# A change to a kernel

A Trainium2 kernel in raw Bass for eight cores. Each change is traced through the code before it is run; then its result is given, and at the end why.

## The inputs

From the reference program:

~~~python
kernel_name = 'mk_hybrid_d1_jaxref_1024_9b812c'
~~~

The reference program's inputs, by name, type and shape, before any split over the cores:

~~~text
L0_attn_a_x: float32 [8, 4096, 1024]
L0_attn_a_Wq: float32 [1024, 1024]
L0_attn_a_bq: float32 [1024]
L0_attn_a_Wk: float32 [1024, 1024]
L0_attn_a_bk: float32 [1024]
L0_attn_a_Wv: float32 [1024, 1024]
L0_attn_a_bv: float32 [1024]
L0_attn_a_Wo: float32 [1024, 1024]
L0_attn_a_bo: float32 [1024]
L0_attn_b_Wq: float32 [1024, 1024]
L0_attn_b_Wk: float32 [1024, 192]
L0_attn_b_Wv: float32 [1024, 192]
L0_attn_b_key_decoder: float32 [32, 16, 3, 2]
L0_attn_b_value_decoder: float32 [16, 192, 64]
L0_attn_b_Wproj: float32 [1024, 1024]
L0_ffn_w1: float32 [1024, 4096]
L0_ffn_b1: float32 [4096]
L0_ffn_w2: float32 [4096, 1024]
L0_ffn_b2: float32 [1024]
~~~

## The kernel

This version passes the check below. Parts that the changes do not touch are left out, as marked.

~~~python
import numpy as np
import ml_dtypes
from contextlib import ExitStack
import concourse.bass as bass
import concourse.mybir as mybir
from concourse.bass_utils import run_bass_kernel_spmd
F32 = mybir.dt.float32
BF16 = mybir.dt.bfloat16
AF = mybir.ActivationFunctionType
ALU = mybir.AluOpType
BFNP = ml_dtypes.bfloat16
D = 1024
S = 4096
NT = 8
NC = 8
H = 16
HD = 64
# ... lines 18 to 31 left out
        E = stack.enter_context
# ... lines 33 to 68 left out
    def sem(self, name):
        if name not in self.sems:
            self.sems[name] = self.stack.enter_context(self.nc.semaphore(name))
        return self.sems[name]
    def wsem(self, i):
        return self.sem(f"w_loaded{i}")
def feat(dram, c0, width=512):
    return dram[:, c0:c0 + width].rearrange("(t p) s -> p t s", p=128)
def chunked(buf, width=512):
    return buf[:, :].rearrange("p (t s) -> p t s", s=width)
def stage_end(k):
    k.stage += 1
    done = k.sem("stage_done")
    nc = k.nc
    nc.tensor.drain().then_inc(done, 1)
    nc.scalar.drain().then_inc(done, 1)
    nc.vector.drain().then_inc(done, 1)
    nc.gpsimd.drain().then_inc(done, 1)
    nc.sync.drain().then_inc(done, 1)
    nc.tensor.wait_ge(done, 5 * k.stage)
    nc.scalar.wait_ge(done, 5 * k.stage)
    nc.vector.wait_ge(done, 5 * k.stage)
    nc.gpsimd.wait_ge(done, 5 * k.stage)
    nc.sync.wait_ge(done, 5 * k.stage)
# ... lines 93 to 101 left out
def load_w(k, i, dst, src):
    k.nc.gpsimd.dma_start(dst, src).then_inc(k.wsem(i), 16)
# ... lines 104 to 145 left out
def kv_pe(k, m):
# ... lines 147 to 156 left out
    def keys(j):
# ... lines 158 to 162 left out
        for half in range(2):
            hs = slice(half * 512, half * 512 + 512)
            for kt in range(NT):
                if j == 0 and half == 0:
                    t.wait_ge(k.wsem(kt), 16)
                t.matmul(pk[:, hs], k.xnt[kt][:, sl],
                         m["wA"][:, kt * D + half * 512:kt * D + half * 512 + 512],
                         start=(kt == 0), stop=False)
            if j == 0 and half == 0:
# ... lines 172 to 174 left out
    def product(c):
        t.wait_ge(k.sem("k_acted"), 8 * (c + 1))
        for tt in range(8):
            j = c * 8 + tt
            for half in range(2):
                ins = t.matmul(m["pks"][half * 32:half * 32 + 1, :], k.ones_c16[:, :],
                               m["kb"][j % NKB][:, half * 512:half * 512 + 512],
                               start=(j == 0), stop=(j == NJT - 1))
        ins.then_inc(k.sem("ks_full"), 1)
        for ft in range(NT):
            for dh in range(2):
# ... lines 186 to 188 left out
                for tt in range(8):
                    j = c * 8 + tt
                    ins = t.matmul(m["pg"][dh][:, :],
# ... lines 192 to 210 left out
    for dh in range(2):
        for et in range(NT):
# ... lines 213 to 215 left out
            pg = m["pg"][n % 2]
            for ft in range(NT):
                t.matmul(pg[:, :], m["wv"][:, ft * D + et * 128:ft * D + et * 128 + 128],
                         m["kb"][ft][:, dh * 512:dh * 512 + 512], start=(ft == 0), stop=False)
            t.matmul(pg[:, :], m["bv16"][:, et * 128:et * 128 + 128],
# ... lines 221 to 225 left out
    for dt in range(NT):
        for oh in range(2):
# ... lines 228 to 230 left out
            for et in range(NT):
                ins = t.matmul(m["pg"][n % 2][:, :], m["xn"][et][:, dt * 128:dt * 128 + 128],
# ... lines 233 to 235 left out
def kv_act(k, m):
    a = k.nc.scalar
    def rstd(j):
# ... lines 239 to 241 left out
        a.drain()
# ... lines 243 to 265 left out
        ins = a.activation(m["kb"][ft][:, :], m["G32"][ft][:, :], AF.Copy)
    ins.then_inc(k.sem("g16_set"), 1)
def kv_dve(k, m):
    v = k.nc.vector
    def stats(j):
# ... lines 271 to 275 left out
        v.drain()
# ... lines 277 to 279 left out
    def apply(j):
# ... lines 281 to 283 left out
        v.drain()
# ... lines 285 to 292 left out
    def add(c):
        for ft in range(NT):
            for dh in range(2):
# ... lines 296 to 298 left out
                if c == 0:
                    v.tensor_copy(m["G32"][ft][:, ds],
                                  m["pg"][dh][:, :]).then_inc(k.sem("g_added"), 1)
                else:
                    v.tensor_tensor(m["G32"][ft][:, ds], m["G32"][ft][:, ds], m["pg"][dh][:, :],
# ... lines 304 to 309 left out
    v.drain().then_inc(k.sem("ones_set"), 1)
# ... lines 311 to 324 left out
    for half in range(2):
        hs = slice(half * 512, half * 512 + 512)
        v.tensor_copy(m["r_ks"][:, hs], m["pks"][half * 32:half * 32 + 1, :])
        ins = v.tensor_single_scalar(m["r_ksz"][:, hs], m["pks"][half * 32:half * 32 + 1, :], 1e-6,
# ... lines 329 to 331 left out
    v.drain()
    for ft in range(0, NT, 2):
        ins = v.tensor_copy(m["kb"][ft][:, :], m["G32"][ft][:, :])
    ins.then_inc(k.sem("g16_set"), 1)
    for dh in range(2):
        for et in range(NT):
            n = dh * NT + et
            v.wait_ge(k.sem("kv_full"), n + 1)
            v.tensor_copy(m["xn"][et][:, dh * 512:dh * 512 + 512],
                          m["pg"][n % 2][:, :]).then_inc(k.sem("kv_copied"), 1)
    for dt in range(NT):
        for oh in range(2):
            n = dt * 2 + oh
            v.wait_ge(k.sem("m_full"), n + 1)
            v.tensor_copy(m["wv"][:, dt * D + oh * 512:dt * D + oh * 512 + 512],
                          m["pg"][n % 2][:, :]).then_inc(k.sem("m_copied"), 1)
# ... lines 348 to 350 left out
def kv(k, m):
    nc = k.nc
    with ExitStack() as pa:
        E = pa.enter_context
# ... lines 355 to 372 left out
        m["ppk"] = [E(nc.psum_tensor(f"ppk{i}", [128, 1024], F32)) for i in range(2)]
        m["ptr"] = E(nc.psum_tensor("ptr", [128, 1024], BF16))
        m["pg"] = [E(nc.psum_tensor(f"pg_{i}", [128, 512], F32)) for i in range(2)]
        m["pks"] = E(nc.psum_tensor("pks", [33, 512], F32))
# ... lines 377 to 382 left out
    stage_end(k)
def mln_pe(k, i, xs, xsq, pmean, psq, square, n):
    t = k.nc.tensor
    if i > 0:
        t.wait_ge(k.sem("fln_var"), i)
    t.wait_ge(k.sem(square), n)
    for f in range(NT):
        t.matmul(pmean[:, :], k.mean_w[:, :], xs[f], start=(f == 0), stop=(f == NT - 1))
    for f in range(NT):
        ins = t.matmul(psq[:, :], k.mean_w[:, :], xsq[:, f * 512:(f + 1) * 512],
                       start=(f == 0), stop=(f == NT - 1))
    ins.then_inc(k.sem("fln_sums"), 1)
def mln_stats_act(k, i, m):
    a = k.nc.scalar
    a.wait_ge(k.sem("fln_sums"), i + 1)
    if i % 8 > 0:
        a.wait_ge(k.sem("fln_done"), i)
    a.activation(m["mean"][:, :], m["pmean"][:, :], AF.Copy)
    a.activation(m["var"][:, :], m["pmean"][:, :], AF.Square).then_inc(k.sem("fln_mean"), 1)
def mln_rstd_act(k, i, m):
    a = k.nc.scalar
    a.wait_ge(k.sem("fln_var"), i + 1)
    a.activation(m["var"][:, :], m["var"][:, :], AF.Ln)
    a.drain()
    a.activation(m["rstd"][:, :], m["var"][:, :], AF.Exp, scale=-0.5).then_inc(k.sem("fln_rstd"), 1)
def mln_var_dve(k, i, m):
    v = k.nc.vector
    v.wait_ge(k.sem("fln_mean"), i + 1 - 8 * (i >= 16))
    v.scalar_tensor_tensor(m["var"][:, :], m["psq"][:, :], EPS, m["var"][:, :],
                           op0=ALU.add, op1=ALU.subtract).then_inc(k.sem("fln_var"), 1)
def mln_apply(v, k, m, xf, c0, f0, n):
    xo = k.xnt_all[:, :].rearrange("p (t s) -> p t s", s=S)[:, f0:f0 + n, c0:c0 + 512]
    v.tensor_tensor(xo, chunked(xf)[:, f0:f0 + n, :],
                    m["mean"][:, None, :].broadcast_to([128, n, 512]), ALU.subtract)
    v.drain()
    return v.tensor_tensor(xo, xo, m["rstd"][:, None, :].broadcast_to([128, n, 512]), ALU.mult)
def mln_piece_dve(k, i, m, xf, c0, f0, n):
    v = k.nc.vector
    if f0 == 0:
        v.wait_ge(k.sem("fln_rstd"), i + 1)
    ins = mln_apply(v, k, m, xf, c0, f0, n)
    if f0 + n == NT:
        ins.then_inc(k.sem("fln_done"), 1)
def mln_tiles(k, E, tag):
    nc = k.nc
    m = {n: E(nc.sbuf_tensor(f"{tag}_{n}", [128, 512], F32)) for n in ("mean", "var", "rstd")}
# ... lines 429 to 435 stand in the diff
    for ch in range(8):
        b = ch % 2
        if ch >= 2:
            q.wait_ge(k.sem(f"res_out{b}"), 16 * (ch // 2))
            q.wait_ge(k.sem("fln_done"), ch - 1)
        q.dma_start(chunked(m["xf"][b]), feat(k.xT, ch * 512)).then_inc(k.sem(f"res_in{b}"), 16)
        if ch > 0:
# ... lines 443 to 448 stand in the diff
    q.wait_ge(k.sem("res_out1"), 64)
def ctx_pe(k, m):
    t = k.nc.tensor
    def queries(ch, o0, o1):
        for ot in range(o0, o1):
            n = ch * NT + ot
            if n >= 3:
                t.wait_ge(k.sem("q_acted"), n - 2)
            for kt in range(NT):
                if n == 0:
                    t.wait_ge(k.wsem(kt), 32)
                ins = t.matmul(m["ppq"][n % 3][:, :],
                               m["wA"][:, kt * D + ot * 128:kt * D + ot * 128 + 128],
                               k.xnt[kt][:, ch * 512:ch * 512 + 512],
                               start=(kt == 0), stop=(kt == NT - 1))
            ins.then_inc(k.sem("q_full"), 1)
    def sums(ch):
        mln_pe(k, ch, [k.xnt[f][:, ch * 512:ch * 512 + 512] for f in range(NT)],
               m["xsq"], m["pmean"], m["psq"], "c_square", NT * (ch + 1))
    queries(0, 0, 8)
    for ch in range(8):
        if ch + 1 < 8:
            queries(ch + 1, 0, 3)
# ... lines 472 to 483 left out
        for ot in range(NT):
# ... lines 485 to 492 left out
def ctx_act(k, m):
    a = k.nc.scalar
    def queries(ch, o0, o1):
        for ot in range(o0, o1):
# ... lines 497 to 502 left out
            a.drain()
# ... lines 504 to 507 left out
    for ch in range(8):
# ... lines 509 to 522 left out
        a.drain()
        a.activation(m["rz"][:, :], m["rz"][:, :], AF.Exp, scale=-1.0).then_inc(k.sem("z_recip"), 1)
        for ot in range(NT):
            os_ = slice(ot * 512, ot * 512 + 512)
            a.wait_ge(k.sem("x1_summed"), ch * NT + ot + 1)
            a.activation(k.xnt[ot][:, ch * 512:ch * 512 + 512], m["xf"][ch % 2][:, os_], AF.Copy)
            a.activation(m["xsq"][:, os_], m["xf"][ch % 2][:, os_],
                         AF.Square).then_inc(k.sem("c_square"), 1)
def ctx_dve(k, m):
# ... lines 532 to 542 left out
    v.drain().then_inc(k.sem("bq_set"), 1)
    for ot in range(NT):
        query(0, ot)
    for ch in range(8):
        b = ch % 2
        for ot in range(NT):
# ... lines 549 to 552 left out
            if ot >= 4 and ch > 0:
                mln_piece_dve(k, ch - 1, m, m["xf"][1 - b], (ch - 1) * 512, ot - 4, 1)
        v.wait_ge(k.sem(f"res_in{b}"), 16 * (ch // 2 + 1))
        v.wait_ge(k.sem("z_recip"), ch + 1)
        for ot in range(NT):
# ... lines 558 to 560 left out
            v.tensor_tensor(m["ot"][n % 2][:, :], m["ppo"][n % 2][:, :], m["rz"][:, :],
                            ALU.mult).then_inc(k.sem("o_scaled"), 1)
            v.drain()
            v.scalar_tensor_tensor(m["xf"][b][:, osl], m["ot"][n % 2][:, :], m["boc"][:, ot:ot + 1],
                                   m["xf"][b][:, osl], op0=ALU.add,
                                   op1=ALU.add).then_inc(k.sem("x1_summed"), 1)
            if ch > 0 and ot % 2 == 0:
                mln_piece_dve(k, ch - 1, m, m["xf"][1 - b], (ch - 1) * 512, 4 + ot // 2, 1)
    mln_var_dve(k, 7, m)
    mln_piece_dve(k, 7, m, m["xf"][1], 7 * 512, 0, 8)
def ctx_pool(k, m):
    for b in range(8):
        k.nc.gpsimd.wait_ge(k.sem("x1_summed"), 7 * b + 2)
        cast_w2(k, b)
def ctx(k, m, ring):
    nc = k.nc
    with ExitStack() as pb:
        E = pb.enter_context
        m["qch"] = [E(nc.sbuf_tensor(f"qch{i}", [128, NT * 512], BF16)) for i in range(2)]
        m["xf"] = [E(nc.sbuf_tensor(f"p1_xf{i}", [128, NT * 512], F32)) for i in range(2)]
        m["xsq"] = E(nc.sbuf_tensor("p1_xsq", [128, NT * 512], BF16))
        m["u"] = [E(nc.sbuf_tensor(f"qu{i}", [128, 512], F32)) for i in range(2)]
        m["e"] = [E(nc.sbuf_tensor(f"qe{i}", [128, 512], BF16)) for i in range(2)]
        m["ot"] = [E(nc.sbuf_tensor(f"ot{i}", [128, 512], F32)) for i in range(2)]
        m["rz"] = E(nc.sbuf_tensor("p1_rz", [128, 512], F32))
        for n in ("bqc", "boc", "nbq", "bq1"):
            m[n] = E(nc.sbuf_tensor(f"p1_{n}", [128, NT], F32))
        m.update(mln_tiles(k, E, "p1"))
        m["ppq"] = [E(nc.psum_tensor(f"ppq{i}", [128, 512], F32)) for i in range(3)]
# ... lines 590 to 597 stand in the diff
def linear_attention(k, ring):
    nc = k.nc
    with ExitStack() as outer:
        E = outer.enter_context
        m = {
            "wA": E(nc.sbuf_tensor("wA", [128, NT * D], BF16)),
            "wv": E(nc.sbuf_tensor("wv", [128, NT * D], BF16)),
            "ksb": E(nc.sbuf_tensor("ksb", [128, NT * 128], BF16)),
        }
        kv(k, m)
# ... lines 608 to 613 stand in the diff
        self.i, self.m, self.xsq, self.square, self.stores = i, m, xsq, square, stores
def tail_over(eng, k, tail):
    eng.wait_ge(k.sem("fln_done"), tail.i + 1)
    for name, n in tail.stores.items():
        eng.wait_ge(k.sem(name), n)
def ring_start(k, ring, r):
    q = k.nc.sync
    if r == 0:
        q.wait_ge(k.sem("w1_cast"), 16 * 8)
    for n in range(NB):
        q.dma_start(ring[n][:, :], k.w1b[:, n * 4096:n * 4096 + 4096]
# ... lines 625 to 645 stand in the diff
    for C in range(4):
        n = r * 4 + C
        if C > 0:
            g.wait_ge(k.sem("ff_out"), 64 * n)
# ... lines 650 to 660 stand in the diff
def ff_pe(k, m, r, tail):
    t = k.nc.tensor
    pph, pyo, ring, h = m["pph"], m["pyo"], m["ring"], m["h"]
    def ln_sums(i):
        c0 = i * HALF
        t.wait_ge(k.sem("fln_cast"), i + 1)
        t.wait_ge(k.sem("fln_var"), 8 + i)
        for f in range(NT):
            t.matmul(m["pmean"][:, :], k.mean_w[:, :], k.xnt[f][:, c0:c0 + HALF],
                     start=(f == 0), stop=(f == NT - 1))
        t.wait_ge(k.sem("fln_square"), i + 1)
        for f in range(NT):
            ins = t.matmul(m["psq"][:, :], k.mean_w[:, :], m["xsq"][:, f * HALF:(f + 1) * HALF],
                           start=(f == 0), stop=(f == NT - 1))
        ins.then_inc(k.sem("fln_sums"), 1)
# ... lines 676 to 688 stand in the diff
                    ws = (jt % 4) * D + kt * 128
                    ins = t.matmul(pph[u % 3][:, :], w[:, ws:ws + 128],
                                   k.xnt[kt][:, c0:c0 + HALF],
                                   start=(kt == 0), stop=(kt == NT - 1))
                ins.then_inc(k.sem("pph_full"), 1)
# ... lines 694 to 723 stand in the diff
    def ln_rstd(i):
        a.wait_ge(k.sem("fln_var"), 8 + i + 1)
        a.activation(m["var"][:, :], m["var"][:, :], AF.Ln)
        a.drain()
        a.activation(m["rstd"][:, :], m["var"][:, :], AF.Exp,
                     scale=-0.5).then_inc(k.sem("fln_rstd"), 1)
    for C in range(4):
        for jt in range(NJ):
            if C == 0 and jt == 0:
                mln_stats_act(k, tail.i, tail.m)
            if C == 0 and jt == 1:
                mln_rstd_act(k, tail.i, tail.m)
# ... lines 736 to 757 stand in the diff
        c0 = i * HALF
        hs = (i % 2) * HALF
        for f in range(NT):
# ... lines 761 to 767 stand in the diff
        v.tensor_copy(m["mean"][:, :], m["pmean"][:, :])
        v.drain()
        v.tensor_tensor(m["rstd"][:, :], m["mean"][:, :], m["mean"][:, :], ALU.mult)
        v.drain()
        v.scalar_tensor_tensor(m["var"][:, :], m["psq"][:, :], EPS, m["rstd"][:, :],
                               op0=ALU.add, op1=ALU.subtract).then_inc(k.sem("fln_var"), 1)
        for f in range(NT):
# ... lines 775 to 780 stand in the diff
            ins = v.tensor_tensor(k.xnt[f][:, c0:c0 + HALF], k.xnt[f][:, c0:c0 + HALF],
# ... lines 782 to 803 stand in the diff
                                      offset=end - (NB - i) * 8192) for i in range(NB)]
def ff(k, r, src, dst, ring, tail):
    nc = k.nc
    with ExitStack() as p:
        E = p.enter_context
        m = {
            "ring": ring,
            "h": E(nc.sbuf_tensor(f"f{r}h", [128, NJ * 1024], BF16)),
            "xf": E(nc.sbuf_tensor(f"f{r}xf", [128, NT * 1024], F32)),
            "pmean": E(nc.psum_tensor(f"f{r}pmean", [128, 512], F32)),
            "psq": E(nc.psum_tensor(f"f{r}psq", [128, 512], F32)),
            "pph": [E(nc.psum_tensor(f"f{r}pph{i}", [128, 512], F32)) for i in range(3)],
            "pyo": [E(nc.psum_tensor(f"f{r}pyo{i}", [128, 512], F32)) for i in range(2)],
        }
        if r == 0:
            m["xsq"] = E(nc.sbuf_tensor("fxsq", [128, NT * HALF], BF16))
            m["mean"] = E(nc.sbuf_tensor("fmean", [128, HALF], F32))
            m["var"] = E(nc.sbuf_tensor("fvar", [128, HALF], F32))
            m["rstd"] = E(nc.sbuf_tensor("frstd", [128, HALF], F32))
        ff_sp(k, m, r)
        ff_pool(k, m, r, src, dst, tail)
# ... lines 825 to 831 stand in the diff
    return {
        "wz": k.at("wz", NT * 2 * VR, BF16, 0),
        "wqp": k.at("wqp", NT * D, BF16, wz),
        "kp": [k.at(f"kp{i}", D, BF16, wz + wqp + i * 2048) for i in range(2)],
        "kn": [k.at(f"kn{i}", D, BF16, wz + wqp + (2 + i) * 2048) for i in range(2)],
        "vdec": [k.at(f"vdec{i}", D, BF16, wz + wqp + (4 + i) * 2048) for i in range(2)],
    }
def zq_load_pool(k, m):
    g = k.nc.gpsimd
    g.wait_ge(k.sem("py_full"), 64)
    g.dma_start(m["wz"][:, :].rearrange("p (t c) -> p t c", c=2 * VR),
                k.di["Wz"][:, :].rearrange("(t p) c -> p t c", p=128)).then_inc(k.sem("wz_in"), 16)
    for h in range(2):
        hs = slice(h * 512, h * 512 + 512)
        g.dma_start(m["wqp"][:, :].rearrange("p (t c) -> p t c", c=D)[:, :, hs],
                    k.di["Wqb_perm"][:, hs].rearrange("(t p) c -> p t c", p=128)
                    ).then_inc(k.sem(f"wqp_in{h}"), 16)
    for i in range(2):
        rs = slice(i * 128, i * 128 + 128)
# ... lines 851 to 858 stand in the diff
def both(q, a, b, src, p, sem, cs=slice(0, S)):
    q.dma_start(a[:, cs], src[p * 128:p * 128 + 128, cs]).then_inc(sem, 16)
    for i in range(4):
        r = p * 128 + (i ^ 1) * 32
        q.dma_start(b[i * 32:i * 32 + 32, cs], src[r:r + 32, cs]).then_inc(sem, 16)
def first_columns_sp(k, m):
    q = k.nc.sync
    q.wait_ge(k.sem("k_out0"), 16)
    both(q, m["kA0"], m["kB0"], k.kraw, 0, k.sem("kraw_first0"), slice(0, 512))
    q.wait_ge(k.sem("q_out0"), 16)
    both(q, m["qA0"], m["qB0"], k.qraw, 0, k.sem("qraw_first0"), slice(0, 512))
    q.wait_ge(k.sem("v_out0"), 16)
    q.dma_start(m["vp0"][:, :], k.vscr[0:1, :, 0:4 * 192].rearrange("o p c -> p (o c)")
# ... lines 872 to 877 stand in the diff
        b = ch % 2
        q.wait_ge(k.sem("zq_dve"), ch * 7 + 3)
        q.wait_ge(k.sem("zq_act"), ch * 7 + 3)
        q.dma_start(feat(k.qraw, ch * 512), chunked(m["qst"][b])).then_inc(k.sem(f"q_out{b}"), 16)
        q.wait_ge(k.sem("zq_dve"), ch * 7 + 5)
        q.wait_ge(k.sem("zq_act"), ch * 7 + 5)
        q.dma_start(feat(k.kraw, ch * 512), chunked(m["kst"][b])).then_inc(k.sem(f"k_out{b}"), 16)
        q.wait_ge(k.sem("zq_dve"), ch * 7 + 7)
        q.wait_ge(k.sem("zq_act"), ch * 7 + 7)
        q.dma_start(k.vscr[:, :, ch * 768:ch * 768 + 768].rearrange("r p c -> p r c"),
                    m["vst"][b][:, :].rearrange("p (r c) -> p r c", c=768)
                    ).then_inc(k.sem(f"v_out{b}"), 16)
        if ch == 2:
            first_columns_sp(k, m)
    for b in range(2):
        q.wait_ge(k.sem(f"q_out{b}"), 64)
        q.wait_ge(k.sem(f"k_out{b}"), 64)
        q.wait_ge(k.sem(f"v_out{b}"), 64)
    q.wait_ge(k.sem("rope_in"), 32)
def zq_pe(k, m):
    t = k.nc.tensor
# ... lines 899 to 908 stand in the diff
            if i != 1:
                ps = group(ch * NG + i // 2)
            for kt in range(NT):
                ws = kt * 2 * VR + i * 128
                ins = t.matmul(ps[:, (i % 2) * 512:(i % 2) * 512 + 512], m["wz"][:, ws:ws + 128],
                               k.xnt[kt][:, cols], start=(kt == 0), stop=(kt == NT - 1))
            if i > 0:
                ins.then_inc(k.sem("zq_full"), 1)
        for ot in range(NT):
            if ch == 0 and ot % 4 == 0:
                t.wait_ge(k.sem(f"wqp_in{ot // 4}"), 16)
            if ot % 2 == 0:
                ps = group(ch * NG + 2 + ot // 2)
            for kt in range(NT):
                ws = kt * D + ot * 128
                ins = t.matmul(ps[:, (ot % 2) * 512:(ot % 2) * 512 + 512], m["wqp"][:, ws:ws + 128],
                               k.xnt[kt][:, cols], start=(kt == 0), stop=(kt == NT - 1))
            if ot % 2 == 1:
                ins.then_inc(k.sem("zq_full"), 1)
        if ch == 0:
            t.wait_ge(k.sem("b16_set"), 1)
        t.wait_ge(k.sem("zq_dve"), ch * 7 + 1)
        t.wait_ge(k.sem("zq_act"), ch * 7 + 1)
        for p in range(NT):
# ... lines 933 to 935 left out
            half = ps[:, (p % 2) * 512:(p % 2) * 512 + 512]
            t.matmul(half, m["b16"][0][:, ps_], zt[:, 0:512], start=True, stop=False)
            ins = t.matmul(half, m["b16"][1][:, ps_], zt[:, 512:1024], start=False, stop=True)
            if p % 2 == 1:
                ins.then_inc(k.sem("zq_full"), 1)
        for tt in range(4):
            ps = group(ch * NG + 10 + tt)
            for half in range(2):
                hs = slice(half * 512, half * 512 + 512)
                t.matmul(ps[:, hs], zt[:, 512 + tt * 128:512 + tt * 128 + 128],
                         m["vdec"][0][:, hs], start=True, stop=False)
                ins = t.matmul(ps[:, hs], zt[:, 1024 + tt * 128:1024 + tt * 128 + 128],
                               m["vdec"][1][:, hs], start=False, stop=True)
            ins.then_inc(k.sem("zq_full"), 1)
def zq_out(m, G):
    ch, i = divmod(G, NG)
    b = ch % 2
    ps = m["pg"][G % 4]
    if i == 0:
        return m["zt"][b][:, 0:1024], ps[:, :]
    if i == 1:
        return m["zt"][b][:, 1024:1536], ps[:, 0:512]
    if i < 6:
        return m["qst"][b][:, (i - 2) * 1024:(i - 1) * 1024], ps[:, :]
    if i < 10:
        return m["kst"][b][:, (i - 6) * 1024:(i - 5) * 1024], ps[:, :]
    tt = i - 10
    return (m["vst5"][b][:, :, tt, 0:3:2, :],
# ... lines 964 to 969 stand in the diff
            a.wait_ge(k.sem(("q_out", "k_out", "v_out")[i // 4] + str(ch % 2)), 16 * (ch // 2))
        if G == 11:
            a.wait_ge(k.sem("vones_set"), 1)
        out, src = zq_out(m, G)
        a.wait_ge(k.sem("zq_full"), G + 1)
# ... lines 975 to 980 stand in the diff
            v.wait_ge(k.sem(("q_out", "k_out", "v_out")[i // 4] + str(ch % 2)), 16 * (ch // 2))
        if G == 10:
            v.wait_ge(k.sem("vones_set"), 1)
        out, src = zq_out(m, G)
        v.wait_ge(k.sem("zq_full"), G + 1)
        v.tensor_copy(out, src).then_inc(k.sem("zq_dve"), 1)
        if G == 2:
            v.wait_ge(k.sem("dec_in"), 16 * 6)
            v.tensor_tensor(m["b16"][0][:, :], m["kp"][0][:, :], m["kn"][0][:, :], ALU.subtract)
            v.tensor_tensor(m["b16"][1][:, :], m["kp"][1][:, :], m["kn"][1][:, :],
                            ALU.subtract).then_inc(k.sem("b16_set"), 1)
def zq(k, m):
    nc = k.nc
    with ExitStack() as bb:
        E = bb.enter_context
        m["b16"] = [E(nc.sbuf_tensor(f"b16_{i}", [128, D], BF16)) for i in range(2)]
        m["zt"] = [E(nc.sbuf_tensor(f"zt{i}", [128, 3 * 512], BF16)) for i in range(2)]
        m["qst"] = [E(nc.sbuf_tensor(f"qst{i}", [128, NT * 512], BF16)) for i in range(2)]
# ... lines 999 to 1005 stand in the diff
        zq_act(k, m)
        zq_dve(k, m)
    stage_end(k)
TILES = [(c, t) for c in range(8) for t in range(4 * c + 4)]
NTL = len(TILES)
def first_col(c, t):
    return max(0, 128 * (t - 4 * c))
def masked(c, t):
    return t >= 4 * c
PARTS = [(0, 512), (512, 1536), (1536, S)]
def first_part(c):
    return 0 if c == 0 else 1 if c < 3 else 2
def attn_pe(k, m):
    t_ = k.nc.tensor
    def scores(g):
        p, i = divmod(g, NTL)
        c, t = TILES[i]
        c0 = first_col(c, t)
        ps, kr, qr = m["psc"][g % 2], m["kr"][p % 2], m["qr"][p % 2]
        tsl = slice(t * 128, t * 128 + 128)
        qs = slice(c * 512 + c0, c * 512 + 512)
        if t == 0 and p == 0:
            t_.wait_ge(k.sem("k_roped"), first_part(c) + 1)
# ... lines 1029 to 1034 left out
        t_.matmul(ps[:, c0:512], kr[0:64, tsl], qr[0:64, qs],
                  start=True, stop=True, tile_position=(0, 0))
        t_.matmul(ps[:, 512 + c0:1024], kr[64:128, tsl], qr[64:128, qs],
                  start=True, stop=True, tile_position=(64, 0)).then_inc(k.sem("s_full"), 1)
    def values(g):
        p, i = divmod(g, NTL)
# ... lines 1041 to 1044 left out
        c0 = first_col(c, t)
# ... lines 1046 to 1056 left out
        t_.matmul(pa[:, c0:512], vp[:, t * 192:t * 192 + 128], eb[:, c0:512],
                  start=(t == 0), stop=(t == 4 * c + 3))
        t_.matmul(pb[:, c0:512], vp[:, t * 192 + 64:t * 192 + 192], eb[:, 512 + c0:1024],
# ... lines 1060 to 1068 left out
def attn_act(k, m):
    a = k.nc.scalar
    for g in range(8 * NTL):
        c, t = TILES[g % NTL]
        c0 = first_col(c, t)
# ... lines 1074 to 1078 left out
        a.activation(eb[:, :, c0:512], ps[:, :, c0:512], AF.Exp,
                     scale=0.125).then_inc(k.sem("e_done"), 1)
def rope(v, dst, xa, xb, cosr, sinr, cs):
    v.tensor_tensor(xa[:, cs], xa[:, cs], cosr[:, cs], ALU.mult)
    v.tensor_tensor(xb[:, cs], xb[:, cs], sinr[:, cs], ALU.mult)
    v.drain()
    return v.tensor_tensor(dst[:, cs], xa[:, cs], xb[:, cs], ALU.add)
def attn_dve(k, m):
# ... lines 1087 to 1093 left out
    def finish(tail):
        p, c = divmod(tail, 8)
# ... lines 1096 to 1098 left out
        v.drain()
# ... lines 1100 to 1103 left out
        v.drain()
        v.reciprocal(den[:, :], den[:, :])
        v.drain()
# ... lines 1107 to 1109 left out
    for i, (c0, c1) in enumerate(PARTS):
        n = "0" if i == 0 else ""
        cs = slice(c0, c1)
# ... lines 1113 to 1118 left out
    for tail in range(64):
        finish(tail)
        p, c = divmod(tail, 8)
# ... lines 1122 to 1127 left out
def proj_first_sp(k, m):
# ... lines 1129 to 1131 left out
    q.dma_start(chunked(m["xf0"]), feat(k.scr2, 0)).then_inc(k.sem("p_res_in0"), 16)
    for ch in range(2):
        q.wait_ge(k.sem(f"y_out{ch}"), 16 * 29)
        q.dma_start(chunked(m["yb"][ch]), feat(k.yscr, ch * 512)).then_inc(k.sem(f"yb_in{ch}"), 16)
def attn_sp(k, m):
    q = k.nc.sync
    def values(p, sem, t0=0, t1=32):
# ... lines 1139 to 1141 left out
    for i, (c0, c1) in enumerate(PARTS):
        if i > 0:
            both(q, m["kA"], m["kB"], k.kraw, 0, k.sem(f"kraw_first{i}"), slice(c0, c1))
            both(q, m["qA"], m["qB"], k.qraw, 0, k.sem(f"qraw_first{i}"), slice(c0, c1))
# ... lines 1146 to 1154 left out
    for tail in range(64):
        p, c = divmod(tail, 8)
# ... lines 1157 to 1172 left out
def attn_pool(k, m):
    g = k.nc.gpsimd
    for n in range(8 * NTL):
        p, i = divmod(n, NTL)
        c, t = TILES[i]
        if p == 1 and t == 0:
            load_w(k, c, m["wpr"][c][:, :], k.di["Wproj"][c * 128:(c + 1) * 128, :])
        if masked(c, t):
            c0 = first_col(c, t)
            eb = m["expb"][n % 4][:, :].rearrange("p (h s) -> p h s", h=2)[:, :, c0:c0 + 128]
            g.wait_ge(k.sem("e_done"), n + 1)
            g.affine_select(eb, eb, [[0, 2], [1, 128]], ALU.is_ge, 0.0, base=0,
                            channel_multiplier=-1).then_inc(k.sem("masked"), 1)
def attn(k, m):
    nc = k.nc
    with ExitStack() as rp:
        E = rp.enter_context
        m["kr"] = [E(nc.sbuf_tensor(f"kr{i}", [128, S], BF16)) for i in range(2)]
        m["qr"] = [E(nc.sbuf_tensor(f"qr{i}", [128, S], BF16)) for i in range(2)]
        m["vp"] = [E(nc.sbuf_tensor(f"vp{i}", [128, 32 * 192], BF16)) for i in range(2)]
        m["expb"] = [E(nc.sbuf_tensor(f"expb{i}", [128, 1024], BF16)) for i in range(4)]
        m["den"] = E(nc.sbuf_tensor("den", [128, 512], F32))
        m["yf"] = E(nc.sbuf_tensor("yf", [128, 512], F32))
        m["yst"] = [E(nc.sbuf_tensor(f"yst{i}", [128, 512], BF16)) for i in range(2)]
        m["psc"] = [E(nc.psum_tensor(f"psc{i}", [128, 1024], F32)) for i in range(2)]
        m["pys"] = [[E(nc.psum_tensor(f"py{s_}{h_}", [128, 512], F32)) for h_ in range(2)]
                    for s_ in range(2)]
        attn_pe(k, m)
        attn_act(k, m)
        attn_dve(k, m)
# ... lines 1203 to 1209 stand in the diff
        q.dma_start(chunked(m["yb"][ch % 2]), feat(k.yscr, ch * 512)).then_inc(k.sem(f"yb_in{ch % 2}"), 16)
    def load_x(ch):
        b = ch % 3
        if ch >= 3:
            q.wait_ge(k.sem(f"x3_out{b}"), 16 * (ch // 3))
            q.wait_ge(k.sem("fln_done"), 16 + ch - 2)
        q.dma_start(chunked(m["xf"][b]), feat(k.scr2, ch * 512)).then_inc(k.sem(f"p_res_in{b}"), 16)
    load_x(1)
    load_x(2)
    for ch in range(8):
        if 2 <= ch + 1 < 8:
# ... lines 1221 to 1226 stand in the diff
def proj_pe(k, m):
    t = k.nc.tensor
    def sums(ch):
        mln_pe(k, 16 + ch, [k.xnt[f][:, ch * 512:ch * 512 + 512] for f in range(NT)],
               m["xsq"][ch % 2], m["pmean"], m["psq"], "p_square", NT * (ch + 1))
    for t_ in range(NT):
        t.wait_ge(k.wsem(t_), k.wloads[t_])
    for ch in range(8):
        t.wait_ge(k.sem(f"yb_in{ch % 2}"), 16 * (ch // 2 + 1))
        for ot in range(NT):
            n = ch * NT + ot
            if n >= 4:
                t.wait_ge(k.sem("x3_summed"), n - 3)
            for kt in range(NT):
                ins = t.matmul(m["pr"][ot % 4][:, :], m["wpr"][kt][:, ot * 128:ot * 128 + 128],
                               m["yb"][ch % 2][:, kt * 512:kt * 512 + 512],
                               start=(kt == 0), stop=(kt == NT - 1))
            ins.then_inc(k.sem("p_full"), 1)
            if ch > 0 and ot == 3:
                sums(ch - 1)
def proj_act(k, m):
    a = k.nc.scalar
    for ch in range(8):
        xs = m["xsq"][ch % 2]
        for ot in range(NT):
# ... lines 1252 to 1256 left out
            a.wait_ge(k.sem("x3_summed"), ch * NT + ot + 1)
            a.activation(k.xnt[ot][:, ch * 512:ch * 512 + 512], m["xf"][ch % 3][:, os_], AF.Copy)
            a.activation(xs[:, os_], m["xf"][ch % 3][:, os_],
                         AF.Square).then_inc(k.sem("p_square"), 1)
def proj_dve(k, m):
    v = k.nc.vector
    def piece(i, f0, n):
        mln_piece_dve(k, 16 + i, m, m["xf"][i % 3], i * 512, f0, n)
    for ch in range(8):
        b = ch % 3
        for ot in range(NT):
            osl = slice(ot * 512, ot * 512 + 512)
            if ot == 0:
                v.wait_ge(k.sem(f"p_res_in{b}"), 16 * (ch // 3 + 1))
            v.wait_ge(k.sem("p_full"), ch * NT + ot + 1)
            v.tensor_tensor(m["xf"][b][:, osl], m["pr"][ot % 4][:, :], m["xf"][b][:, osl],
                            ALU.add).then_inc(k.sem("x3_summed"), 1)
            if ch > 1 and ot < 2:
                piece(ch - 2, 6 + ot, 1)
            if ch > 0 and ot == 4:
                mln_var_dve(k, 16 + ch - 1, m)
            if ch > 0 and ot >= 5:
                piece(ch - 1, (ot - 5) * 2, 2)
    piece(6, 6, 2)
    mln_var_dve(k, 16 + 7, m)
    piece(7, 0, 8)
def proj(k, wpr, ring, first):
    nc = k.nc
    with ExitStack() as p3:
        E = p3.enter_context
        m = {
            "wpr": wpr,
            "yb": first["yb"],
            "xf": [first["xf0"]] + [E(nc.sbuf_tensor(f"p3_xf{i}", [128, NT * 512], F32))
                                    for i in (1, 2)],
            "xsq": [E(nc.sbuf_tensor(f"p3_xsq{i}", [128, NT * 512], BF16)) for i in range(2)],
# ... lines 1293 to 1300 stand in the diff
    return Tail(23, m, m["xsq"][1], "p_square", {"x3_out0": 48, "x3_out1": 48, "x3_out2": 32})
def softmax_attention(k, wpr, first):
    nc = k.nc
    with ExitStack() as outer:
        E = outer.enter_context
        m = {
            "cosr": E(nc.sbuf_tensor("cosr", [128, S], BF16)),
            "sinr": E(nc.sbuf_tensor("sinr", [128, S], BF16)),
        }
        m.update(k.zq_w)
        for i, n in enumerate(("kA", "kB", "qA", "qB")):
            m[n] = k.at(n, S, BF16, i * 8192)
            m[n + "0"] = k.at(n + "0", 512, BF16, 2 * ZQ_W + i * 1024)
        m["vp0"] = k.at("vp0", 4 * 192, BF16, 2 * ZQ_W + 4 * 1024)
        zq(k, m)
        m["wpr"] = wpr
        m["first"] = first
        attn(k, m)
def build_program():
    nc = bass.Bass("TRN2", target_bir_lowering=False)
    with ExitStack() as stack:
        k = Kern(nc, stack)
        ring = ff_ring(k, 0)
        k.zq_w = zq_weights(k)
        tail = linear_attention(k, ring)
        ff(k, 0, k.scr1, k.scr2, ring, tail)
        with ExitStack() as second:
# ... lines 1328 to 1335 left out
            ring = ff_ring(k, 1)
            tail = proj(k, wpr, ring, first)
        ff(k, 1, k.scr3, k.outT, ring, tail)
    return nc
def _host_prep(inputs):
# ... lines 1341 to 1387 left out
    half = HD // 2
    freq = 1.0 / 10000.0 ** (np.arange(half, dtype=np.float32) / half)
# ... lines 1390 to 1407 left out
~~~

## The check

Each version is built for the chip and then run in the instruction-level simulator with its race detector on. The run must end, and the outputs must be finite and agree with the reference within bounds. A version can fail by a data race, a semaphore race, a deadlock, NaN or inf, wrong values, a read of memory that it has not written, or a refusal by the build. The simulator fills memory that was never written with NaN and refuses most reads of bytes that still belong to an earlier tile.

## Change 1, to the kernel above

~~~diff
--- before.py
+++ after.py
@@ -429,7 +429,7 @@
     m["pmean"] = E(nc.psum_tensor(f"{tag}_pmean", [128, 512], F32))
     m["psq"] = E(nc.psum_tensor(f"{tag}_psq", [128, 512], F32))
     return m
-def ctx_sp(k, m):
+def ctx_sp(k, m, ring):
     q = k.nc.sync
     q.dma_start(m["bqc"][:, :], k.di["bqc"][:, :]).then_inc(k.sem("bqo_in"), 16)
     q.dma_start(m["boc"][:, :], k.di["boc"][:, :]).then_inc(k.sem("bqo_in"), 16)
@@ -443,6 +443,8 @@
             q.wait_ge(k.sem("x1_summed"), NT * ch)
             q.dma_start(feat(k.scr1, (ch - 1) * 512), chunked(m["xf"][1 - b])
                         ).then_inc(k.sem(f"res_out{1 - b}"), 16)
+        if ch == 6:
+            ring_start(k, ring, 0)
     q.wait_ge(k.sem("x1_summed"), NT * 8)
     q.dma_start(feat(k.scr1, 7 * 512), chunked(m["xf"][1])).then_inc(k.sem("res_out1"), 16)
     q.wait_ge(k.sem("res_out0"), 64)
@@ -590,8 +592,7 @@
         m["ppo"] = [E(nc.psum_tensor(f"ppo{i}", [128, 512], F32)) for i in range(2)]
         m["pz"] = E(nc.psum_tensor("pz", [128, 512], F32))
         ctx_pool(k, m)
-        ctx_sp(k, m)
-        ring_start(k, ring, 0)
+        ctx_sp(k, m, ring)
         ctx_pe(k, m)
         ctx_act(k, m)
         ctx_dve(k, m)
@@ -608,6 +609,7 @@
         ctx(k, m, ring)
     return Tail(7, m, m["xsq"], "c_square", {"res_out0": 64, "res_out1": 64})
 NB = 4
+NBLK = 24
 HALF = 512
 class Tail:
     def __init__(self, i, m, xsq, square, stores):
@@ -625,21 +627,21 @@
                     ).then_inc(k.sem(f"blk_in{n}"), 16)
 def ff_sp(k, m, r):
     q = k.nc.sync
-    for n in range(NB, 64):
-        b = n % 16
+    for n in range(NB, 4 * NBLK):
+        b = n % NBLK
         src = k.w1b if b < 8 else k.w2b
         if r == 0 and n == 8:
             q.wait_ge(k.sem("w2_cast"), 16 * 8)
-        C, o = divmod(n - NB, 16)
+        C, o = divmod(n - NB, NBLK)
         if o < 8:
             q.wait_ge(k.sem("pph_full"), ((r * 4 + C) * 8 + o + 1) * 8)
         else:
-            q.wait_ge(k.sem("py_full"), ((r * 4 + C) * 8 + o - 7) * 2)
+            q.wait_ge(k.sem("py_full"), (r * 4 + C) * 16 + o - 7)
         q.dma_start(m["ring"][n % NB][:, :],
                     src[:, (b % 8) * 4096:(b % 8) * 4096 + 4096]
                     ).then_inc(k.sem(f"blk_in{n % NB}"), 16)
     for i in range(NB):
-        q.wait_ge(k.sem(f"blk_in{i}"), 16 * (r + 1) * 64 // NB)
+        q.wait_ge(k.sem(f"blk_in{i}"), 16 * (r + 1) * 4 * NBLK // NB)
 def ff_pool(k, m, r, src, dst, tail):
     g = k.nc.gpsimd
     tail_over(g, k, tail)
@@ -650,11 +652,13 @@
             if r == 0:
                 g.wait_ge(k.sem("fln_done"), 8 + 2 * C)
         g.dma_start(chunked(m["xf"], 1024), feat(src, C * 1024, 1024)).then_inc(k.sem("ff_res_in"), 16)
-        for o in range(0, NT, 2):
-            g.wait_ge(k.sem("y_summed"), 16 * n + 2 * o + 4)
-            rows = dst[o * 128:o * 128 + 256, C * 1024:C * 1024 + 1024]
+        for i in range(4):
+            half, o = i // 2, i % 2 * 4
+            g.wait_ge(k.sem("y_summed"), 16 * n + 4 * i + 4)
+            rows = dst[o * 128:o * 128 + 512, C * 1024 + half * HALF:C * 1024 + half * HALF + HALF]
             g.dma_start(rows.rearrange("(t p) s -> p t s", p=128),
-                        chunked(m["xf"], 1024)[:, o:o + 2, :]).then_inc(k.sem("ff_out"), 16)
+                        chunked(m["xf"], 1024)[:, o:o + 4, half * HALF:half * HALF + HALF]
+                        ).then_inc(k.sem("ff_out"), 16)
     if r == 0:
         zq_load_pool(k, k.zq_w)
     g.wait_ge(k.sem("ff_out"), 64 * 4 * (r + 1))
@@ -676,13 +680,15 @@
     for C in range(4):
         t.wait_ge(k.sem("fln_done"), r * 16 + 2 * C + 2)
         for jt in range(NJ):
-            n = r * 64 + C * 16 + jt // 4
+            n = (r * 4 + C) * NBLK + jt // 4
             if jt % 4 == 0:
                 t.wait_ge(k.sem(f"blk_in{n % NB}"), 16 * (n // NB + 1))
             w = ring[n % NB]
             for half in range(2):
                 u = ((r * 4 + C) * NJ + jt) * 2 + half
                 c0 = C * 1024 + half * HALF
+                if r == 1 and u < 256 + 3:
+                    t.wait_ge(k.sem("x3_summed"), 61 + u % 3)
                 if u >= 3:
                     t.wait_ge(k.sem("h_acted"), u - 2)
                 for kt in range(NT):
@@ -694,30 +700,31 @@
             if C == 0 and jt == 0:
                 mln_pe(k, tail.i, [k.xnt[f][:, 7 * 512:8 * 512] for f in range(NT)], tail.xsq,
                        tail.m["pmean"], tail.m["psq"], tail.square, NT * 8)
-            if r == 0 and C > 0 and jt in (7, 15):
-                ln_sums((C - 1) * 2 + jt // 8)
+            if r == 0 and C > 0 and jt == 7:
+                ln_sums(C * 2 - 1)
         t.wait_ge(k.sem("h_acted"), (r * 4 + C + 1) * NJ * 2)
-        for ot in range(NT):
-            n = r * 64 + C * 16 + 8 + ot
-            t.wait_ge(k.sem(f"blk_in{n % NB}"), 16 * (n // NB + 1))
-            w = ring[n % NB]
-            for half in range(2):
-                u = ((r * 4 + C) * NT + ot) * 2 + half
+        for half in range(2):
+            for ot in range(NT):
+                n = (r * 4 + C) * NBLK + 8 + half * NT + ot
+                t.wait_ge(k.sem(f"blk_in{n % NB}"), 16 * (n // NB + 1))
+                w = ring[n % NB]
+                u = (r * 4 + C) * 2 * NT + half * NT + ot
                 if u >= 2:
                     t.wait_ge(k.sem("y_summed"), u - 1)
                 for jt in range(NJ):
                     hs = jt * 1024 + half * HALF
-                    ins = t.matmul(pyo[half][:, :], w[:, jt * 128:jt * 128 + 128],
+                    ins = t.matmul(pyo[ot % 2][:, :], w[:, jt * 128:jt * 128 + 128],
                                    h[:, hs:hs + HALF], start=(jt == 0), stop=(jt == NJ - 1))
                 ins.then_inc(k.sem("py_full"), 1)
+                if r == 0 and half == 1 and ot == 2:
+                    ln_sums(C * 2)
     if r == 0:
-        ln_sums(6)
         ln_sums(7)
 def ff_act(k, m, r, tail):
     a = k.nc.scalar
     def ln_square(i):
         xs = chunked(m["xf"], 1024)[:, :, (i % 2) * HALF:(i % 2) * HALF + HALF]
-        a.wait_ge(k.sem("y_summed"), (i // 2 * NT + NT) * 2)
+        a.wait_ge(k.sem("y_summed"), (i + 1) * NT)
         if i > 0:
             a.wait_ge(k.sem("fln_sums"), 8 + i)
         a.activation(chunked(m["xsq"]), xs, AF.Square).then_inc(k.sem("fln_square"), 1)
@@ -736,22 +743,21 @@
             if C == 0 and jt == 8:
                 tail_over(a, k, tail)
             if r == 0 and C > 0 and jt == 2:
-                ln_square((C - 1) * 2)
+                ln_square(C * 2 - 1)
             if r == 0 and C > 0 and jt == 10:
-                ln_rstd((C - 1) * 2)
-                ln_square((C - 1) * 2 + 1)
-            if r == 0 and C > 0 and jt == 18:
-                ln_rstd((C - 1) * 2 + 1)
+                ln_rstd(C * 2 - 1)
             for half in range(2):
                 u = ((r * 4 + C) * NJ + jt) * 2 + half
                 hs = jt * 1024 + half * HALF
                 a.wait_ge(k.sem("pph_full"), u + 1)
                 a.activation(m["h"][:, hs:hs + HALF], m["pph"][u % 3][:, :], AF.Gelu,
                              bias=k.b1_s[:, jt:jt + 1]).then_inc(k.sem("h_acted"), 1)
+        if r == 0:
+            ln_square(C * 2)
+            ln_rstd(C * 2)
     if r == 0:
-        for i in (6, 7):
-            ln_square(i)
-            ln_rstd(i)
+        ln_square(7)
+        ln_rstd(7)
 def ff_dve(k, m, r):
     v = k.nc.vector
     def ln_cast(i):
@@ -761,7 +767,7 @@
             ins = v.tensor_copy(k.xnt[f][:, c0:c0 + HALF],
                                 m["xf"][:, f * 1024 + hs:f * 1024 + hs + HALF])
         ins.then_inc(k.sem("fln_cast"), 1)
-    def ln_norm(i):
+    def ln_centre(i):
         c0 = i * HALF
         hs = (i % 2) * HALF
         v.wait_ge(k.sem("fln_sums"), 8 + i + 1)
@@ -775,6 +781,8 @@
             v.tensor_tensor(k.xnt[f][:, c0:c0 + HALF],
                             m["xf"][:, f * 1024 + hs:f * 1024 + hs + HALF], m["mean"][:, :],
                             ALU.subtract)
+    def ln_scale(i):
+        c0 = i * HALF
         v.wait_ge(k.sem("fln_rstd"), 8 + i + 1)
         v.drain()
         for f in range(NT):
@@ -782,22 +790,26 @@
                                   m["rstd"][:, :], ALU.mult)
         ins.then_inc(k.sem("fln_done"), 1)
     for C in range(4):
-        for ot in range(NT):
-            for half in range(2):
-                u = ((r * 4 + C) * NT + ot) * 2 + half
+        for half in range(2):
+            for ot in range(NT):
+                u = (r * 4 + C) * 2 * NT + half * NT + ot
                 xs = slice(ot * 1024 + half * HALF, ot * 1024 + half * HALF + HALF)
                 if ot == 0 and half == 0:
                     v.wait_ge(k.sem("ff_res_in"), 16 * (r * 4 + C + 1))
                 v.wait_ge(k.sem("py_full"), u + 1)
-                v.scalar_tensor_tensor(m["xf"][:, xs], m["pyo"][half][:, :],
+                v.scalar_tensor_tensor(m["xf"][:, xs], m["pyo"][ot % 2][:, :],
                                        k.b2_s[:, ot:ot + 1], m["xf"][:, xs], op0=ALU.add,
                                        op1=ALU.add).then_inc(k.sem("y_summed"), 1)
+                if r == 0 and half == 1 and ot == 3:
+                    ln_centre(C * 2)
+                if r == 0 and half == 1 and ot == 4:
+                    ln_scale(C * 2)
+            if r == 0:
+                v.drain()
+                ln_cast(C * 2 + half)
         if r == 0:
-            v.drain()
-            ln_cast(C * 2)
-            ln_cast(C * 2 + 1)
-            ln_norm(C * 2)
-            ln_norm(C * 2 + 1)
+            ln_centre(C * 2 + 1)
+            ln_scale(C * 2 + 1)
 def ff_ring(k, r):
     end = k.nc.sbuf_usable_end // 32 * 32
     return [k.nc.alloc_sbuf_tensor_at(f"f{r}ring{i}", [128, 4096], BF16,
@@ -825,7 +837,8 @@
         ff_pe(k, m, r, tail)
         ff_act(k, m, r, tail)
         ff_dve(k, m, r)
-    stage_end(k)
+    if r == 1:
+        stage_end(k)
 NG = 14
 def zq_weights(k):
     wz, wqp = NT * 2 * VR * 2, NT * D * 2
@@ -851,8 +864,13 @@
         g.dma_start(m["kp"][i][:, :], k.di["KDpos"][rs, :]).then_inc(k.sem("dec_in"), 16)
         g.dma_start(m["kn"][i][:, :], k.di["KDneg"][rs, :]).then_inc(k.sem("dec_in"), 16)
         g.dma_start(m["vdec"][i][:, :], k.di["Vdec"][rs, :]).then_inc(k.sem("dec_in"), 16)
+def ff_over(eng, k):
+    eng.wait_ge(k.sem("py_full"), 64)
+    eng.wait_ge(k.sem("fln_done"), 16)
+    eng.wait_ge(k.sem("ff_out"), 64 * 4)
 def zq_pool(k, m):
     g = k.nc.gpsimd
+    ff_over(g, k)
     for b in range(2):
         g.memset(m["vst5"][b][:, :, :, 1:2, :], 1.0)
     g.drain().then_inc(k.sem("vones_set"), 1)
@@ -872,6 +890,7 @@
                 ).then_inc(k.sem("vp_first"), 16)
 def zq_sp(k, m):
     q = k.nc.sync
+    ff_over(q, k)
     q.dma_start(m["cosr"][:, :], k.di["COSR"][:, :]).then_inc(k.sem("rope_in"), 16)
     q.dma_start(m["sinr"][:, :], k.di["SINR"][:, :]).then_inc(k.sem("rope_in"), 16)
     for ch in range(8):
@@ -899,10 +918,13 @@
     def group(G):
         if G >= 4:
             t.wait_ge(k.sem("zq_act" if G % 2 else "zq_dve"), (G - 4) // 2 + 1)
+        if G == 3:
+            t.wait_ge(k.sem("fln_var"), 16)
         return m["pg"][G % 4]
     for ch in range(8):
         cols = slice(ch * 512, ch * 512 + 512)
         zt = m["zt"][ch % 2]
+        t.wait_ge(k.sem("fln_done"), 8 + ch + 1)
         if ch == 0:
             t.wait_ge(k.sem("wz_in"), 16)
         for i in range(3):
@@ -964,6 +986,7 @@
             ps[:, :].rearrange("p (r h d) -> p r h d", h=2, d=64))
 def zq_act(k, m):
     a = k.nc.scalar
+    ff_over(a, k)
     for G in range(1, 8 * NG, 2):
         ch, i = divmod(G, NG)
         if ch >= 2 and i in (3, 7, 11):
@@ -975,6 +998,7 @@
         a.activation(out, src, AF.Copy).then_inc(k.sem("zq_act"), 1)
 def zq_dve(k, m):
     v = k.nc.vector
+    ff_over(v, k)
     for G in range(0, 8 * NG, 2):
         ch, i = divmod(G, NG)
         if ch >= 2 and i in (2, 6, 10):
@@ -999,7 +1023,8 @@
         m["kst"] = [E(nc.sbuf_tensor(f"kst{i}", [128, NT * 512], BF16)) for i in range(2)]
         m["vst"] = [E(nc.sbuf_tensor(f"vst{i}", [128, 8 * 768], BF16)) for i in range(2)]
         m["vst5"] = [w[:, :].rearrange("p (r t g d) -> p r t g d", r=8, t=4, g=3) for w in m["vst"]]
-        m["pg"] = [E(nc.psum_tensor(f"pg{i}", [128, 1024], F32)) for i in range(4)]
+        pg = [E(nc.psum_tensor(f"pg{i}", [128, 1024], F32)) for i in range(4)]
+        m["pg"] = pg[1:] + pg[:1]
         zq_pool(k, m)
         zq_sp(k, m)
         zq_pe(k, m)
@@ -1203,7 +1228,7 @@
         attn_sp(k, m)
         attn_pool(k, m)
     stage_end(k)
-def proj_sp(k, m):
+def proj_sp(k, m, ring):
     q = k.nc.sync
     def load_y(ch):
         q.wait_ge(k.sem("p_full"), NT * (ch - 1))
@@ -1221,6 +1246,8 @@
             load_y(ch + 1)
         if 3 <= ch + 1 < 8:
             load_x(ch + 1)
+        if ch == 6:
+            ring_start(k, ring, 1)
         q.wait_ge(k.sem("x3_summed"), NT * (ch + 1))
         q.dma_start(feat(k.scr3, ch * 512), chunked(m["xf"][ch % 3])
                     ).then_inc(k.sem(f"x3_out{ch % 3}"), 16)
@@ -1293,8 +1320,7 @@
         }
         m.update(mln_tiles(k, E, "p3"))
         m["pr"] = [E(nc.psum_tensor(f"pr{i}", [128, 512], F32)) for i in range(4)]
-        proj_sp(k, m)
-        ring_start(k, ring, 1)
+        proj_sp(k, m, ring)
         proj_pe(k, m)
         proj_act(k, m)
         proj_dve(k, m)
~~~

### Trace

1. Hunks in order.
 - `ctx_sp(k, m, ring)`: `ring_start(k, ring, 0)` moves from after the SP loop to `ch == 6`.
 - `NBLK = 24`: per C, 8 w1 blocks and 16 w2 blocks (w2 streamed twice).
 - `ff_sp`: block indices, `pph_full`/`py_full` thresholds, final `blk_in` count.
 - `ff_pool`: stores become four [128, 4, 512] pieces, half-major.
 - `ff_pe`: new block index, `x3_summed` wait for r = 1, half-outer order, `pyo[ot % 2]`, moved `ln_sums`.
 - `ff_act`: moved `ln_square`/`ln_rstd`, new `y_summed` threshold.
 - `ff_dve`: `ln_norm` split into `ln_centre` and `ln_scale`, half-outer.
 - `ff`: `stage_end` only for r = 1. `ff_over` is added to four zq engines; zq PE gets `fln_done` and `fln_var` waits.
 - `m["pg"] = pg[1:] + pg[:1]` rotates the PSUM.
 - `proj_sp(k, m, ring)`: `ring_start(k, ring, 1)` moves to `ch == 6`.

2. Ring indices. Block n goes to slot n % 4, and b = n % 24. b = 0..7 is w1; b = 8..15 and 16..23 both give w2 columns (b % 8)*4096. PE uses `(r * 4 + C) * NBLK + 8 + half * NT + ot`, so half 1, ot 0 is b = 16, column 0: matches. Slot reuse at n waits for block n − 4. For n = 4 it waits `pph_full` 8 (4 jt × 2 halves). For n = 12, o = 8, it waits `py_full` 1. For n = 95, C = 3, o = 19, it waits 48 + 12 = 60, which is block 91 (half 1, ot 3, u = 59). All fit. Each slot receives 24 blocks per r; the last wait is 16·24·(r+1), and r = 1 begins at n = 96, slot 0, value 400. One DMA is in flight per slot, so no mixed increments.

3. Does early ring loading lose an ordering? Formerly the first `blk_in` followed SP's `x1_summed`/`x3_summed` waits, so PE's first `pph` writes were ordered after the preceding phase's DVE reads. For r = 1, proj has pmean, psq, pr0..3 in banks 0..5, and ff has pph0..2 in banks 2..4. u = 256, 257, 258 give pph 1, 2, 0 and waits 62, 63, 61. The last uses of pr1, pr2, pr0 are n = 61, 62, 60, so sums 62, 63, 61: exact. pyo0 on pr3's bank comes after `h_acted`, and ACT's first act waits `fln_sums` 24, fed by `p_square` 64 and hence `x3_summed` 64.

4. Same for r = 0: pph shares banks with ppq. The chunk 7 context matmuls consume `qch`, which derives from ppq, before PE reaches ff; the wait itself is in lines left out. pyo lies on ppo; `mln_pe` at jt 0 waits `c_square` 64, which follows `x1_summed` 64. Closed.

5. Early ring SBUF. In ctx, the last allocated tiles are the mean/var/rstd group. PE already read the old ring beside their chunk 7 use, so in a growing stack nothing in ctx shares the ring. In proj, the old load could also run beside `piece(6, 6, 2)` and `piece(7, 0, 8)`, so `xf` and the mln tiles are clear. `yb` and `wpr`, however, are finished before `x3_summed` 64, so the old order proves nothing for them; their placement is in the lines left out. This stays open, without evidence of overlap.

6. h writes before `tail_over`. ACT writes jt 0..7, the first 16 KiB of h. For r = 0 that is where `wA` (16 KiB, first tile of the freed stack) stood, last read by PE queries before `fln_sums` 8. jt 8 onward follows `fln_done` 8 and both store counts. For r = 1 the first freed tile is in lines left out.

7. Half-outer ff. u = C·16 + half·8 + ot, parity equals ot % 2, so `y_summed` ≥ u − 1 frees exactly `pyo[ot % 2]`. Pool store i waits 16n + 4i + 4; i = 2 (half 1, o = 0) waits 16n + 12, the sums of half 1, ot 0..3. Both DMA sides are [128, 4, 512]. Four stores keep 64 per C.

8. LayerNorm cycle, C = 0. DVE finishes half 0 (`y_summed` 8), drains and casts, `fln_cast` 1. ACT, after jt 31, `ln_square(0)` waits 8. PE after half 1, ot 2 runs `ln_sums(0)`: `fln_cast` 1, `fln_var` 8, `fln_square` 1 are all reachable. DVE after ot 3 needs `fln_sums` 9, given; it raises `fln_var` 9. ACT `ln_rstd(0)` raises `fln_rstd` 9. DVE after ot 4 scales. PE at ot 5 needs only `y_summed` 4 + 8 = 12, given before `ln_centre`. No cycle.

9. The odd half, C = 1. ACT jt 2 `ln_square(1)` waits `y_summed` 16 and `fln_sums` 9. PE jt 7 `ln_sums(1)`; DVE `ln_centre(1)`; ACT jt 10 `ln_rstd(1)`. Pool loads xf for C = 1 only after `fln_done` 10. PE's products start without xf, so it blocks nobody. The last trip, i = 7, runs after the loops on PE and ACT, and at the end of C = 3 on DVE. Thresholds fit.

10. Statistics buffers. `ln_centre(i)` writes mean, rstd and var on DVE after `ln_scale(i-1)`, which waited `fln_rstd`, so ACT's reads of var and writes of rstd are done. pmean/psq are rewritten after `fln_var` 8 + i. The Trainium skill (VectorE) warns that the automatic pipeline flush does not make read-after-write safe; explicit drains stand between mean, square and var, and before scaling and casting. xnt columns are overwritten only after their h products, since `py_full` follows them.

11. Missing barrier, SBUF. Pool, SP, ACT and DVE pass `ff_over`: `py_full` 64 ends reads of h and ring; `fln_done` 16 ends reads of xf, fxsq and statistics; `ff_out` 256 ends stores. Totals match r = 0 (4 × 16, 8 + 8, 4 × 64). PE writes no SBUF; its reads of weights use `wz_in`, `wqp_in`, `b16_set`, and xnt uses `fln_done` 9 + ch. `zq_load_pool` is unchanged with `py_full` 64 still the end of products.

12. Missing barrier, PSUM. Rotated groups: G0 banks 2,3; G1 banks 4,5; G2 banks 6,7; G3 banks 0,1. pph reads end with `h_acted` 256, already waited by PE. pyo in banks 5,6: PE's `ln_sums(7)` waited `fln_cast` 8, which DVE raises after `y_summed` 64. pmean/psq: G3 waits `fln_var` 16, after DVE's last read. The Trainium skill (PSUM) asks for guarding by bank; every bank is guarded.

13. Semaphore totals afterwards: `fln_var` 16 and `fln_done` 16 are unchanged for proj; `stage_done` counts by `k.stage`, which simply skips one. Names `ring`, `NB`, `NBLK` exist when called.

14. No fault is found on the printed lines. The riskiest new access is zq writing over ff's PSUM and SBUF without the barrier, closed by `ff_over` and `t.wait_ge(k.sem("fln_var"), 16)`. The remaining doubt is the placement of `wpr` and `yb` against the second ring. The forecast is a pass.

Verdict before the run: it passes the check (chance of passing: 80 in 100).

### Result

The version passed the check. It also gave the right result on a Trainium2 chip.

## Why change 1 passed

A near version failed with a data race:

~~~text
PsumBankConflict: PSUM bank conflict (core 0): DVE READ(pr1) and the earlier PE WRITE(f1pph1) both use PSUM bank 3, partitions 0-31, and nothing orders them: the earlier instruction is PE instruction #13320 and engine DVE is only synchronized with PE instructions through #13296.
Prior Instruction I-26589 :  PE Matmult out=[dt.float32@f1pph1_set:[[512, 128], [1, 512]]] in=[dt.bfloat16@xnt_set+28672:[[32768, 128], [1, 512]], dt.bfloat16@f1ring0_25068_set+896:[[4096, 128], [1, 128]]] start_tensor_calc=False stop_tensor_calc=True tile_size=(128, 128) tile_position=(0, 0)  update:S[pph_full]++1
[cut]
~~~

From that version to this one:

~~~diff
--- before.py
+++ after.py
@@ -688,4 +688,6 @@
                 u = ((r * 4 + C) * NJ + jt) * 2 + half
                 c0 = C * 1024 + half * HALF
+                if r == 1 and u < 256 + 3:
+                    t.wait_ge(k.sem("x3_summed"), 61 + u % 3)
                 if u >= 3:
                     t.wait_ge(k.sem("h_acted"), u - 2)
~~~

The weakest point is the handover from `proj` to the second feed-forward pass. `ring_start(k, ring, 1)` now runs at `ch == 6`, so the first `blk_in` no longer follows SP's last wait `q.wait_ge(k.sem("x3_summed"), NT * (ch + 1))`, which is 64. That wait used to hold PE's first `pph` writes behind DVE's last reads of `pr`. The allocations put pr0, pr1, pr2 and f1pph0, f1pph1, f1pph2 in banks 2, 3 and 4, in that order.

The near version shows the result: DVE's `READ(pr1)` and PE's `WRITE(f1pph1)` share bank 3 and nothing orders them. The differing lines, `t.wait_ge(k.sem("x3_summed"), 61 + u % 3)`, close it. For u = 256, 257, 258 the writes go to pph1, pph2, pph0 and the waits are 62, 63, 61. The last reads of pr1, pr2 and pr0 are n = 61, 62 and 60, and DVE counts each read as n + 1.

The rule is in the Trainium skill's PSUM page: two engines must not access one bank and quadrant at once, and such a collision raises an error on the chip. The message names this pair. The near version on a chip: not run.

The trace in hindsight. The forecast was right. Step 3 decided it: it named the lost order, paired pr0..2 with pph0..2 bank by bank and recounted the waits as 62, 63, 61. Step 12 closes the removed barrier's PSUM side by bank, and step 11 its SBUF side. Steps 4, 5 and 6 leaned partly on left-out lines: the context matmuls, the placement of `wpr` and `yb` beside the second ring, and the first freed tile of the second pass. The passing run leaves no reported conflict at these places, so those doubts are settled for the simulator.

To carry over. When a DMA start moves earlier, list which engine waits the old position supplied indirectly. For each PSUM bank the next phase reuses, check that its first write waits for the last read of the old tile.
